# Pre-norm gated attention followed by a routed top-2 mixture of experts

A Trainium2 kernel in Tile, and a series of changes to it. Each change is traced through the code, then its result is given.

For each of eight batches, `attention` normalises 512 tokens as four row tiles. It projects them transposed on the TensorEngine, rotates queries and keys, forms squared-ReLU scores with a relative bias from `bias_sb`, and adds the gated result to the residual. `route` normalises twice, picks the top two experts by softmax probability, and writes the transposed gates to `g_dram`. `experts` runs all eight experts, multiplies each output by its gate broadcast from `g_dram`, and accumulates into `acc`. Batch b + 1 is attended and routed in the code before the experts of batch b. Weights and tables stay in `const`, other SBUF and PSUM tiles rotate through pool slots, and Tile places every semaphore wait and slot release.

## The reference

~~~python
import numpy as np
import jax
import jax.numpy as jnp
def _softmax(x, axis=-1):
    return jax.nn.softmax(x, axis=axis)
def _gelu(x):
    return jax.nn.gelu(x, approximate=True)
def _silu(x):
    return jax.nn.silu(x)
def _sigmoid(x):
    return jax.nn.sigmoid(x)
def _layernorm(x, axis=-1, eps=1e-05):
    m = jnp.mean(x, axis=axis, keepdims=True)
    v = jnp.var(x, axis=axis, keepdims=True)
    return (x - m) / jnp.sqrt(v + eps)
def _scatter_add(tgt, idx, src, axis=0):
    return tgt.at[idx].add(src)
def _segment_sum(src, seg, n):
    return jax.ops.segment_sum(src, seg, n)
kernel_name = 'mk_seq_preln_d1_jaxref_r8_f1b352'
def setup_inputs(seed: int=0):
    np.random.seed(seed)
    _w = jnp.asarray
    def _L0_attn_setup():
        import jax, jax.numpy as jnp
        import numpy as np
        import math
        S = 128
        EPS = 1e-05
        def _rope_seq(x):
            B, L, two, s = x.shape
            half = s // 2
            pos = jnp.arange(L, dtype=jnp.float32)[:, None]
            inv_freq = 10000.0 ** (jnp.arange(half, dtype=jnp.float32) / half)
            sinusoid = pos[..., None] * inv_freq[None, None, :]
            sin = jnp.sin(sinusoid)
            cos = jnp.cos(sinusoid)
            x1, x2 = jnp.split(x, 2, axis=-1)
            return jnp.concatenate([x1 * cos - x2 * sin, x2 * cos + x1 * sin], axis=-1)
        key = jax.random.key(seed)
        ks = jax.random.split(key, 8)
        B, L, D = (8, 128, 128)
        E = 2 * D
        x = jax.random.normal(ks[0], (B, L, D), dtype=jnp.float32)
        g = jnp.ones((1,), dtype=jnp.float32)
        uv_w = jax.random.normal(ks[1], (2 * E + S, D), dtype=jnp.float32) * 0.02
        gamma = jax.random.uniform(ks[2], (2, S), dtype=jnp.float32)
        beta = jax.random.uniform(ks[3], (2, S), dtype=jnp.float32)
        w_rel = jax.random.uniform(ks[4], (2 * L - 1,), dtype=jnp.float32)
        o_w = jax.random.normal(ks[5], (D, E), dtype=jnp.float32) * 0.02
        res_scale = jnp.ones((D,), dtype=jnp.float32)
        return {'x': x, 'g': g, 'uv_w': uv_w, 'gamma': gamma, 'beta': beta, 'w_rel': w_rel, 'o_w': o_w, 'res_scale': res_scale}
    _L0_attn_in = _L0_attn_setup()
    def _L0_ffn_setup():
        import jax, jax.numpy as jnp
        import numpy as np
        B, S, H, F, E, K = (4, 512, 128, 512, 8, 2)
        LN_EPS = 1e-05
        key = jax.random.key(seed)
        kx, kr, k1, k2 = jax.random.split(key, 4)
        x = jax.random.normal(kx, (B, S, H), dtype=jnp.float32)
        gamma = jnp.ones((H,), jnp.float32)
        beta = jnp.zeros((H,), jnp.float32)
        Wr = jax.random.normal(kr, (H, E), jnp.float32) * 0.02
        br = jnp.zeros((E,), jnp.float32)
        W1 = jax.random.normal(k1, (E, H, F), jnp.float32) * (1.0 / np.sqrt(H))
        b1 = jnp.zeros((E, F), jnp.float32)
        W2 = jax.random.normal(k2, (E, F, H), jnp.float32) * (1.0 / np.sqrt(F))
        b2 = jnp.zeros((E, H), jnp.float32)
        return {'x': x, 'gamma': gamma, 'beta': beta, 'Wr': Wr, 'br': br, 'W1': W1, 'b1': b1, 'W2': W2, 'b2': b2}
    _L0_ffn_in = _L0_ffn_setup()
    _d = {'L0_attn_x': _L0_attn_in['x'], 'L0_attn_g': _L0_attn_in['g'], 'L0_attn_uv_w': _L0_attn_in['uv_w'], 'L0_attn_gamma': _L0_attn_in['gamma'], 'L0_attn_beta': _L0_attn_in['beta'], 'L0_attn_w_rel': _L0_attn_in['w_rel'], 'L0_attn_o_w': _L0_attn_in['o_w'], 'L0_attn_res_scale': _L0_attn_in['res_scale'], 'L0_ffn_gamma': _L0_ffn_in['gamma'], 'L0_ffn_beta': _L0_ffn_in['beta'], 'L0_ffn_Wr': _L0_ffn_in['Wr'], 'L0_ffn_br': _L0_ffn_in['br'], 'L0_ffn_W1': _L0_ffn_in['W1'], 'L0_ffn_b1': _L0_ffn_in['b1'], 'L0_ffn_W2': _L0_ffn_in['W2'], 'L0_ffn_b2': _L0_ffn_in['b2']}
    _x0 = _d['L0_attn_x']
    _d['L0_attn_x'] = jax.random.normal(jax.random.fold_in(jax.random.key(seed), 1), (8, 512, 128), dtype=_x0.dtype)
    del _x0
    return _d
def reference(L0_attn_x, L0_attn_g, L0_attn_uv_w, L0_attn_gamma, L0_attn_beta, L0_attn_w_rel, L0_attn_o_w, L0_attn_res_scale, L0_ffn_gamma, L0_ffn_beta, L0_ffn_Wr, L0_ffn_br, L0_ffn_W1, L0_ffn_b1, L0_ffn_W2, L0_ffn_b2):
    def _L0_attn_ref(x, g, uv_w, gamma, beta, w_rel, o_w, res_scale):
        import jax, jax.numpy as jnp
        import numpy as np
        import math
        S = 128
        EPS = 1e-05
        def _rope_seq(x):
            B, L, two, s = x.shape
            half = s // 2
            pos = jnp.arange(L, dtype=jnp.float32)[:, None]
            inv_freq = 10000.0 ** (jnp.arange(half, dtype=jnp.float32) / half)
            sinusoid = pos[..., None] * inv_freq[None, None, :]
            sin = jnp.sin(sinusoid)
            cos = jnp.cos(sinusoid)
            x1, x2 = jnp.split(x, 2, axis=-1)
            return jnp.concatenate([x1 * cos - x2 * sin, x2 * cos + x1 * sin], axis=-1)
        B, L, D = x.shape
        E = (uv_w.shape[0] - S) // 2
        sqrt_s = math.sqrt(S)
        norm = jnp.linalg.norm(x, axis=-1, keepdims=True) * D ** (-0.5)
        xn = x / jnp.maximum(norm, EPS) * g
        uv = jax.nn.silu(xn @ uv_w.T)
        u = uv[..., :E]
        v = uv[..., E:2 * E]
        base = uv[..., 2 * E:]
        base = base[:, :, None, :] * gamma[None, None] + beta
        base = _rope_seq(base)
        q = base[:, :, 0]
        k = base[:, :, 1]
        qk = jnp.einsum('bis,bjs->bij', q, k)
        idx = jnp.arange(L)[None, :] - jnp.arange(L)[:, None] + (L - 1)
        qk = qk + w_rel[idx][None]
        kernel = jnp.square(jax.nn.relu(qk / sqrt_s))
        out = u * jnp.einsum('bij,bje->bie', kernel, v)
        out = out @ o_w.T
        return x * res_scale + out
    def _L0_ffn_ref(x, gamma, beta, Wr, br, W1, b1, W2, b2):
        import jax, jax.numpy as jnp
        import numpy as np
        B, S, H, F, E, K = (4, 512, 128, 512, 8, 2)
        LN_EPS = 1e-05
        residual = x
        mu = jnp.mean(x, axis=-1, keepdims=True)
        var = jnp.var(x, axis=-1, keepdims=True)
        xn = (x - mu) * jax.lax.rsqrt(var + LN_EPS) * gamma + beta
        probs = jax.nn.softmax(xn @ Wr + br, axis=-1)
        scores, idx = jax.lax.top_k(probs, K)
        def expert_fn(w):
            W1_e, b1_e, W2_e, b2_e = w
            return jax.nn.relu(xn @ W1_e + b1_e) @ W2_e + b2_e
        full = jax.lax.map(expert_fn, (W1, b1, W2, b2))
        full = jnp.moveaxis(full, 0, 2)
        c = jnp.einsum('ef,efh->eh', jax.nn.relu(b1), W2) + b2
        c_total = c.sum(axis=0)
        sel_full = jnp.take_along_axis(full, idx[..., None], axis=2)
        c_sel = c[idx]
        output = jnp.sum(scores[..., None] * (sel_full - c_sel + c_total), axis=2)
        return residual + output
    x = L0_attn_x
    x = x + _L0_attn_ref(_layernorm(x, axis=-1), L0_attn_g, L0_attn_uv_w, L0_attn_gamma, L0_attn_beta, L0_attn_w_rel, L0_attn_o_w, L0_attn_res_scale)
    x = x + _L0_ffn_ref(_layernorm(x, axis=-1), L0_ffn_gamma, L0_ffn_beta, L0_ffn_Wr, L0_ffn_br, L0_ffn_W1, L0_ffn_b1, L0_ffn_W2, L0_ffn_b2)
    return x
~~~

## The kernel

This version passes the check below.

~~~python
import math
from contextlib import ExitStack
import numpy as np
import concourse.bass as bass
import concourse.tile as tile
from concourse import mybir
from concourse._compat import with_exitstack
from concourse.masks import make_identity
F32 = mybir.dt.float32
AF = mybir.ActivationFunctionType
ALU = mybir.AluOpType
AX = mybir.AxisListType
PSUM = bass.MemoryType.PSUM
P = 128
@with_exitstack
def preln_attn_moe_kernel(
    ctx: ExitStack,
    tc: tile.TileContext,
    x: bass.AP,
    g: bass.AP,
    uvT: bass.AP,
    gbcols: bass.AP,
    rel: bass.AP,
    owT: bass.AP,
    res_scale: bass.AP,
    fgb: bass.AP,
    wr: bass.AP,
    br: bass.AP,
    w1: bass.AP,
    b1T: bass.AP,
    w2: bass.AP,
    b2T: bass.AP,
    cosT: bass.AP,
    sinT: bass.AP,
    out: bass.AP,
):
    nc = tc.nc
    B, L, D = x.shape
    E = owT.shape[0]
    NE, _, F = w1.shape
    NT = L // P
    NEC = E // P
    NFC = F // P
    BW = 2 * L - P
    EPS = 1e-5
    const = ctx.enter_context(tc.tile_pool(name="const", bufs=1))
    io = ctx.enter_context(tc.tile_pool(name="io", bufs=3))
    work = ctx.enter_context(tc.tile_pool(name="work", bufs=2))
    small = ctx.enter_context(tc.tile_pool(name="small", bufs=3))
    dram = ctx.enter_context(
        tc.tile_pool(name="dram", bufs=2, space=bass.MemoryType.DRAM)
    )
    ps = ctx.enter_context(tc.tile_pool(name="ps", bufs=3, space=PSUM))
    ps_h = ctx.enter_context(tc.tile_pool(name="ps_h", bufs=3, space=PSUM))
    ps_o = ctx.enter_context(tc.tile_pool(name="ps_o", bufs=2, space=PSUM))
    def load_x(b):
        t = io.tile([P, NT, D], F32, tag="x", name=f"x_{b}")
        nc.sync.dma_start(t, x[b].rearrange("(c p) d -> p c d", p=P))
        return t
    xs = {0: load_x(0)}
    uv_sb = const.tile([D, uvT.shape[1]], F32, name="uv_sb")
    nc.sync.dma_start(uv_sb, uvT)
    gb_sb = const.tile([P, 8], F32, name="gb_sb")
    nc.sync.dma_start(gb_sb, gbcols)
    g_sb = const.tile([P, 1], F32, name="g_sb")
    nc.sync.dma_start(g_sb, g.to_broadcast([P, 1]))
    cos_sb = const.tile([P, L], F32, name="cos_sb")
    nc.sync.dma_start(cos_sb, cosT)
    sin_sb = const.tile([P, L], F32, name="sin_sb")
    nc.sync.dma_start(sin_sb, sinT)
    rs_sb = const.tile([P, D], F32, name="rs_sb")
    nc.sync.dma_start(rs_sb, res_scale.to_broadcast([P, D]))
    bias_sb = const.tile([P, BW], F32, name="bias_sb")
    nc.sync.dma_start(bias_sb, rel)
    ow_sb = const.tile([P, NEC, D], F32, name="ow_sb")
    nc.sync.dma_start(ow_sb, owT.rearrange("(c p) d -> p c d", p=P))
    fgb_sb = const.tile([P, 2], F32, name="fgb_sb")
    nc.sync.dma_start(fgb_sb, fgb)
    wr_sb = const.tile([D, NE], F32, name="wr_sb")
    nc.sync.dma_start(wr_sb, wr)
    br_sb = const.tile([P, NE], F32, name="br_sb")
    nc.sync.dma_start(br_sb, br.to_broadcast([P, NE]))
    b1_sb = const.tile([P, NE, NFC], F32, name="b1_sb")
    nc.sync.dma_start(b1_sb, b1T)
    b2_sb = const.tile([P, NE], F32, name="b2_sb")
    nc.sync.dma_start(b2_sb, b2T)
    w1_sb, w2_sb = [], []
    for e in range(NE):
        t1 = const.tile([D, F], F32, name=f"w1_{e}")
        nc.sync.dma_start(t1, w1[e])
        t2 = const.tile([P, NFC, D], F32, name=f"w2_{e}")
        nc.sync.dma_start(t2, w2[e].rearrange("(c p) d -> p c d", p=P))
        w1_sb.append(t1)
        w2_sb.append(t2)
    ident = const.tile([P, P], F32, name="ident")
    make_identity(nc, ident)
    eps_sb = const.tile([P, 1], F32, name="eps_sb")
    nc.vector.memset(eps_sb, EPS)
    desc = const.tile([P, NE], F32, name="desc")
    for e in range(NE):
        nc.vector.memset(desc[:, e : e + 1], float(NE - e))
    rope = []
    for j in range(2):
        gc = const.tile([P, L], F32, name=f"gc_{j}")
        gs = const.tile([P, L], F32, name=f"gs_{j}")
        gb = const.tile([P, L], F32, name=f"gb_{j}")
        tb = work.tile([P, L], F32, tag="rope_t", name=f"rope_tb_{j}")
        nc.vector.tensor_scalar(gc, cos_sb, gb_sb[:, j : j + 1], None, ALU.mult)
        nc.vector.tensor_scalar(gs, sin_sb, gb_sb[:, 2 + j : 3 + j], None, ALU.mult)
        nc.vector.tensor_scalar(tb, cos_sb, gb_sb[:, 4 + j : 5 + j], None, ALU.mult)
        nc.vector.scalar_tensor_tensor(
            gb, sin_sb, gb_sb[:, 6 + j : 7 + j], tb, ALU.mult, ALU.add
        )
        rope.append((gc, gs, gb))
    def squares_summed(src, name):
        sq = work.tile([P, NT, D], F32, tag="sq", name=f"sq_{name}")
        nc.gpsimd.tensor_tensor(sq, src, src, ALU.mult)
        ss = small.tile([P, NT], F32, tag="ss", name=f"ss_{name}")
        nc.vector.tensor_reduce(ss, sq, AX.X, ALU.add)
        return ss
    def layernorm(dst, src, name):
        mean = small.tile([P, NT], F32, tag="mean", name=f"mean_{name}")
        nc.vector.tensor_reduce(mean, src, AX.X, ALU.add)
        nc.vector.tensor_scalar(mean, mean, 1.0 / D, None, ALU.mult)
        for c in range(NT):
            nc.vector.tensor_scalar(
                dst[:, c, :], src[:, c, :], mean[:, c : c + 1], None, ALU.subtract
            )
        rstd = squares_summed(dst, name)
        nc.scalar.activation(rstd, rstd, AF.Sqrt, bias=eps_sb, scale=1.0 / D)
        nc.vector.reciprocal(rstd, rstd)
        for c in range(NT):
            nc.vector.tensor_scalar(
                dst[:, c, :], dst[:, c, :], rstd[:, c : c + 1], None, ALU.mult
            )
    def transposed(src, name):
        pt = ps.tile([P, L], F32, tag="ps", name=f"pt_{name}")
        for c in range(NT):
            nc.tensor.transpose(pt[:, c * P : (c + 1) * P], src[:, c, :], ident)
        return pt
    def attention(b):
        x_t = xs.pop(b)
        if b + 1 < B:
            xs[b + 1] = load_x(b + 1)
        xl = work.tile([P, NT, D], F32, tag="xl", name=f"xl_{b}")
        layernorm(xl, x_t, f"a{b}")
        nrm = squares_summed(xl, f"n{b}")
        nc.scalar.activation(nrm, nrm, AF.Sqrt, scale=1.0 / D)
        nc.vector.tensor_scalar(nrm, nrm, EPS, None, ALU.max)
        nc.vector.reciprocal(nrm, nrm)
        xn = work.tile([P, NT, D], F32, tag="xn", name=f"xn_{b}")
        for c in range(NT):
            nc.vector.tensor_scalar(
                xn[:, c, :], xl[:, c, :], nrm[:, c : c + 1], g_sb, ALU.mult, ALU.mult
            )
        xr = work.tile([P, NT, D], F32, tag="xr", name=f"xr_{b}")
        nc.gpsimd.tensor_tensor(
            xr, xl, rs_sb.unsqueeze(1).to_broadcast([P, NT, D]), ALU.mult
        )
        nc.gpsimd.tensor_tensor(xr, xr, x_t, ALU.add)
        pt = transposed(xn, f"a{b}")
        xnT = work.tile([P, L], F32, tag="xnT", name=f"xnT_{b}")
        nc.vector.tensor_copy(xnT, pt)
        def projected(col, dst, name):
            pp = ps.tile([P, L], F32, tag="ps", name=name)
            nc.tensor.matmul(
                pp, uv_sb[:, col : col + P], xnT, start=True, stop=True
            )
            nc.scalar.activation(dst, pp, AF.Silu)
        bT = work.tile([P, L], F32, tag="bT", name=f"bT_{b}")
        projected(2 * E, bT, f"pb_{b}")
        bsT = work.tile([P, L], F32, tag="bsT", name=f"bsT_{b}")
        projected(2 * E + P, bsT, f"pbs_{b}")
        v = work.tile([P, NT, E], F32, tag="v", name=f"v_{b}", bufs=1)
        for h in range(NT // 2):
            pv = ps.tile([P, 2, E], F32, tag="ps", name=f"pv_{b}_{h}")
            for c in range(2):
                at = (2 * h + c) * P
                nc.tensor.matmul(
                    pv[:, c, :],
                    xnT[:, at : at + P],
                    uv_sb[:, E : 2 * E],
                    start=True,
                    stop=True,
                )
            nc.scalar.activation(v[:, 2 * h : 2 * h + 2, :], pv, AF.Silu)
        u = work.tile([P, NEC, L], F32, tag="u", name=f"u_{b}", bufs=1)
        for c in range(NEC):
            projected(c * P, u[:, c, :], f"pu_{b}_{c}")
        qk = []
        for j, eng in ((0, nc.vector), (1, nc.gpsimd)):
            gc, gs, gb = rope[j]
            t = work.tile([P, L], F32, tag="rope_t", name=f"rope_t_{b}_{j}")
            r = work.tile([P, L], F32, tag=f"rope_{j}", name=f"rope_{b}_{j}")
            eng.tensor_tensor(r, bT, gc, ALU.mult)
            eng.tensor_tensor(t, bsT, gs, ALU.mult)
            eng.tensor_tensor(r, r, t, ALU.add)
            eng.tensor_tensor(r, r, gb, ALU.add)
            qk.append(r)
        q, k = qk
        kern = work.tile([P, NT, L], F32, tag="kern", name=f"kern_{b}", bufs=1)
        for jt in range(NT):
            psc = ps.tile([P, L], F32, tag="ps", name=f"psc_{b}_{jt}")
            nc.tensor.matmul(
                psc, k[:, jt * P : (jt + 1) * P], q, start=True, stop=True
            )
            at = L - P - jt * P
            t = work.tile([P, L], F32, tag="sc", name=f"sc_{b}_{jt}")
            nc.vector.tensor_tensor(t, psc, bias_sb[:, at : at + L], ALU.add)
            nc.vector.scalar_tensor_tensor(
                kern[:, jt, :], t, 0.0, t, ALU.max, ALU.mult
            )
        ua = work.tile([P, NEC, L], F32, tag="ua", name=f"ua_{b}", bufs=1)
        for c in range(NEC):
            pav = ps.tile([P, L], F32, tag="ps", name=f"pav_{b}_{c}")
            for jt in range(NT):
                nc.tensor.matmul(
                    pav,
                    v[:, jt, c * P : (c + 1) * P],
                    kern[:, jt, :],
                    start=(jt == 0),
                    stop=(jt == NT - 1),
                )
            nc.vector.scalar_tensor_tensor(
                ua[:, c, :], pav, 1.0 / P, u[:, c, :], ALU.mult, ALU.mult
            )
        po = ps.tile([P, NT, D], F32, tag="ps", name=f"pout_{b}")
        for it in range(NT):
            for c in range(NEC):
                nc.tensor.matmul(
                    po[:, it, :],
                    ua[:, c, it * P : (it + 1) * P],
                    ow_sb[:, c, :],
                    start=(c == 0),
                    stop=(c == NEC - 1),
                )
        x1 = work.tile([P, NT, D], F32, tag="x1", name=f"x1_{b}")
        nc.vector.tensor_tensor(x1, po, xr, ALU.add)
        return x1
    def route(b, x1):
        res = work.tile([P, NT, D], F32, tag="res", name=f"res_{b}")
        layernorm(res, x1, f"r{b}")
        xn = work.tile([P, NT, D], F32, tag="fxn", name=f"fxn_{b}")
        layernorm(xn, res, f"f{b}")
        nc.gpsimd.tensor_tensor(res, res, x1, ALU.add)
        pt = transposed(xn, f"f{b}")
        xT = work.tile([P, L], F32, tag="fxT", name=f"fxT_{b}")
        nc.vector.tensor_scalar(
            xT, pt, fgb_sb[:, 0:1], fgb_sb[:, 1:2], ALU.mult, ALU.add
        )
        pl = ps.tile([P, NT, NE], F32, tag="ps", name=f"pl_{b}")
        for c in range(NT):
            nc.tensor.matmul(
                pl[:, c, :], xT[:, c * P : (c + 1) * P], wr_sb, start=True, stop=True
            )
        def wide(name):
            return small.tile([P, NT, NE], F32, tag=name, name=f"{name}_{b}")
        def narrow(name):
            return small.tile([P, NT], F32, tag=name, name=f"{name}_{b}")
        def over_experts(t):
            return t.unsqueeze(2).to_broadcast([P, NT, NE])
        def over_tokens(t):
            return t.unsqueeze(1).to_broadcast([P, NT, NE])
        p = wide("probs")
        nc.vector.tensor_tensor(p, pl, over_tokens(br_sb), ALU.add)
        m = narrow("lmax")
        nc.vector.tensor_reduce(m, p, AX.X, ALU.max)
        nc.vector.tensor_tensor(p, p, over_experts(m), ALU.subtract)
        nc.scalar.activation(p, p, AF.Exp)
        s = narrow("lsum")
        nc.vector.tensor_reduce(s, p, AX.X, ALU.add)
        nc.vector.reciprocal(s, s)
        nc.vector.tensor_tensor(p, p, over_experts(s), ALU.mult)
        def first_max(t, name):
            m = narrow(f"{name}_m")
            nc.vector.tensor_reduce(m, t, AX.X, ALU.max)
            one = wide(f"{name}_one")
            nc.vector.tensor_tensor(one, t, over_experts(m), ALU.is_equal)
            nc.vector.tensor_tensor(one, one, over_tokens(desc), ALU.mult)
            at = narrow(f"{name}_at")
            nc.vector.tensor_reduce(at, one, AX.X, ALU.max)
            nc.vector.tensor_tensor(one, one, over_experts(at), ALU.is_equal)
            return one
        one1 = first_max(p, "top1")
        rest = wide("rest")
        nc.vector.scalar_tensor_tensor(rest, one1, -2.0, p, ALU.mult, ALU.add)
        one2 = first_max(rest, "top2")
        gate = wide("gate")
        nc.vector.tensor_tensor(gate, one1, one2, ALU.add)
        nc.vector.tensor_tensor(gate, gate, p, ALU.mult)
        pg = ps.tile([P, L], F32, tag="ps", name=f"pg_{b}")
        for c in range(NT):
            nc.tensor.transpose(pg[:NE, c * P : (c + 1) * P], gate[:, c, :], ident)
        gT = work.tile([NE, L], F32, tag="gT", name=f"gT_{b}")
        nc.vector.tensor_copy(gT, pg[:NE, :])
        g_dram = dram.tile([NE, L], F32, tag="g_dram", name=f"g_dram_{b}")
        nc.sync.dma_start(g_dram, gT)
        return xT, gT, g_dram, res
    def own_terms():
        rb1 = const.tile([P, NE, NFC], F32, name="rb1")
        nc.vector.tensor_scalar(rb1, b1_sb, 0.0, None, ALU.max)
        pc = ps.tile([P, NE], F32, tag="ps", name="pc")
        for e in range(NE):
            for c in range(NFC):
                nc.tensor.matmul(
                    pc[:, e : e + 1],
                    w2_sb[e][:, c, :],
                    rb1[:, e, c : c + 1],
                    start=(c == 0),
                    stop=(c == NFC - 1),
                )
        cT = const.tile([P, NE], F32, name="cT")
        nc.vector.tensor_tensor(cT, pc, b2_sb, ALU.add)
        tot = const.tile([P, 1], F32, name="c_total")
        nc.vector.tensor_reduce(tot, cT, AX.X, ALU.add)
        dT = const.tile([P, NE], F32, name="dT")
        nc.vector.tensor_tensor(dT, b2_sb, cT, ALU.subtract)
        nc.vector.tensor_scalar(dT, dT, tot, None, ALU.add)
        pd = ps.tile([P, P], F32, tag="ps", name="pd")
        nc.tensor.transpose(pd[:NE, :], dT, ident)
        d = const.tile([NE, P], F32, name="d_sb")
        nc.vector.tensor_copy(d, pd[:NE, :])
        return d
    def experts(b, xT, gT, g_dram, res):
        acc = work.tile([P, L], F32, tag="acc", name=f"acc_{b}")
        pd = ps.tile([P, L], F32, tag="ps", name=f"pdt_{b}")
        nc.tensor.matmul(pd, d_sb, gT, start=True, stop=True)
        nc.vector.tensor_copy(acc, pd)
        for e in range(NE):
            gate_b = io.tile([P, L], F32, tag="gate_b", name=f"gate_b_{b}_{e}", bufs=4)
            nc.sync.dma_start(gate_b, g_dram[e : e + 1, :].to_broadcast([P, L]))
            h = work.tile([P, NFC, L], F32, tag="h", name=f"h_{b}_{e}")
            for c in range(NFC):
                ph = ps_h.tile([P, L], F32, tag="ph", name=f"ph_{b}_{e}_{c}")
                nc.tensor.matmul(
                    ph, w1_sb[e][:, c * P : (c + 1) * P], xT, start=True, stop=True
                )
                nc.scalar.activation(
                    h[:, c, :], ph, AF.Relu, bias=b1_sb[:, e, c : c + 1]
                )
            po = ps_o.tile([P, L], F32, tag="po", name=f"po_{b}_{e}")
            for c in range(NFC):
                nc.tensor.matmul(
                    po,
                    w2_sb[e][:, c, :],
                    h[:, c, :],
                    start=(c == 0),
                    stop=(c == NFC - 1),
                )
            t = work.tile([P, L], F32, tag="gated", name=f"gated_{b}_{e}")
            nc.vector.tensor_tensor(t, po, gate_b, ALU.mult)
            nc.gpsimd.tensor_tensor(acc, acc, t, ALU.add)
        py = ps.tile([P, NT, D], F32, tag="ps", name=f"py_{b}")
        for c in range(NT):
            nc.tensor.transpose(py[:, c, :], acc[:, c * P : (c + 1) * P], ident)
        y = io.tile([P, NT, D], F32, tag="y", name=f"y_{b}")
        nc.vector.tensor_tensor(y, py, res, ALU.add)
        nc.sync.dma_start(out[b].rearrange("(c p) d -> p c d", p=P), y)
    routed = route(0, attention(0))
    d_sb = own_terms()
    for b in range(B):
        ahead = route(b + 1, attention(b + 1)) if b + 1 < B else None
        experts(b, *routed)
        routed = ahead
def _rope_tables(L, S):
    half = S // 2
    inv_freq = (10000.0 ** (np.arange(half) / half)).astype(np.float32)
    angle = np.arange(L, dtype=np.float32)[None, :] * inv_freq[:, None]
    cos = np.cos(angle.astype(np.float64)).astype(np.float32)
    sin = np.sin(angle.astype(np.float64)).astype(np.float32)
    return np.concatenate([cos, cos]), np.concatenate([-sin, sin])
def kernel(
    L0_attn_x,
    L0_attn_g,
    L0_attn_uv_w,
    L0_attn_gamma,
    L0_attn_beta,
    L0_attn_w_rel,
    L0_attn_o_w,
    L0_attn_res_scale,
    L0_ffn_gamma,
    L0_ffn_beta,
    L0_ffn_Wr,
    L0_ffn_br,
    L0_ffn_W1,
    L0_ffn_b1,
    L0_ffn_W2,
    L0_ffn_b2,
):
    import concourse.bacc as bacc
    from concourse.bass_utils import run_bass_kernel_spmd
    B, L, D = L0_attn_x.shape
    S = L0_attn_gamma.shape[1]
    E = (L0_attn_uv_w.shape[0] - S) // 2
    NE, F = L0_ffn_b1.shape
    swap = np.r_[S // 2 : S, 0 : S // 2]
    uvT = np.asarray(L0_attn_uv_w).T
    gamma, beta = np.asarray(L0_attn_gamma).T, np.asarray(L0_attn_beta).T
    at = np.arange(P)[:, None] - np.arange(2 * L - P)[None, :] + 2 * L - 1 - P
    at = np.minimum(at, L0_attn_w_rel.shape[0] - 1)
    cos, sin = _rope_tables(L, S)
    arrays = {
        "x": L0_attn_x,
        "g": np.reshape(L0_attn_g, (1, 1)),
        "uvT": np.concatenate([uvT, uvT[:, 2 * E :][:, swap]], 1),
        "gbcols": np.concatenate([gamma, gamma[swap], beta, beta[swap]], 1),
        "rel": np.asarray(L0_attn_w_rel)[at],
        "owT": np.asarray(L0_attn_o_w).T,
        "res_scale": np.reshape(L0_attn_res_scale, (1, D)),
        "fgb": np.stack([L0_ffn_gamma, L0_ffn_beta], 1),
        "wr": L0_ffn_Wr,
        "br": np.reshape(L0_ffn_br, (1, NE)),
        "w1": L0_ffn_W1,
        "b1T": np.reshape(L0_ffn_b1, (NE, F // P, P)).transpose(2, 0, 1),
        "w2": L0_ffn_W2,
        "b2T": np.asarray(L0_ffn_b2).T,
        "cosT": cos,
        "sinT": sin,
    }
    arrays = {f"in_{n}": np.ascontiguousarray(a) for n, a in arrays.items()}
    nc = bacc.Bacc("TRN2", target_bir_lowering=False, num_devices=1)
    args = [
        nc.dram_tensor(n, a.shape, mybir.dt.from_np(a.dtype), kind="ExternalInput").ap()
        for n, a in arrays.items()
    ]
    args.append(nc.dram_tensor("out_x", (B, L, D), F32, kind="ExternalOutput").ap())
    with tile.TileContext(nc) as tc:
        preln_attn_moe_kernel(tc, *args)
    r = run_bass_kernel_spmd(nc, [arrays], core_ids=[0])
    return r.results[0]["out_x"]
~~~

## The check

Each version is built for the chip and then run in the instruction-level simulator with its race detector on. The run must end, and the outputs must be finite and agree with the reference within bounds. A version can fail by a data race (a PSUM bank conflict among them), a semaphore race, a deadlock, NaN or inf, wrong values, a read of memory that it has not written, or a refusal by the build. The simulator fills memory that was never written with NaN and refuses most reads of bytes that still belong to an earlier tile. Tile gives a tile its slot at its first write; tiles of one tag take their slots in the order in which the code first writes them, while other ready work may be reordered; a deadlock over slots is found when the kernel is built.

## Change 1, to the kernel above

~~~diff
--- before.py
+++ after.py
@@ -71,7 +71,9 @@
     rs_sb = const.tile([P, D], F32, name="rs_sb")
     nc.sync.dma_start(rs_sb, res_scale.to_broadcast([P, D]))
     bias_sb = const.tile([P, BW], F32, name="bias_sb")
-    nc.sync.dma_start(bias_sb, rel)
+    nc.sync.dma_start(
+        bias_sb, bass.AP(tensor=rel.tensor, offset=P - 1, ap=[[-1, P], [1, BW]])
+    )
     ow_sb = const.tile([P, NEC, D], F32, name="ow_sb")
     nc.sync.dma_start(ow_sb, owT.rearrange("(c p) d -> p c d", p=P))
     fgb_sb = const.tile([P, 2], F32, name="fgb_sb")
~~~

The load of `bias_sb` now reads `rel` through a hand-built access pattern that starts at element P - 1, steps back one element per partition and forward one per column. Two things are to be checked: whether element P - 1 - p + c of the flat `rel` array the host builds is the bias that `bias_sb[p, c]` must hold, and whether every such run of BW elements stays inside the intended data.

The host fills row p from `at = np.arange(P)[:, None] - np.arange(2 * L - P)[None, :] + 2 * L - 1 - P`, so `rel[p, c]` is w_rel at index 895 + p - c, which `np.minimum` caps at 254, the last of its 255 entries. This is the value `bias_sb[p, c]` must hold. Rows have 896 elements. While 127 - p + c is below 896 it lies in row 0, where the index before the cap is 768 + p - c, 127 short.

Partition 0 reads elements 127 to 1022 of 128 * 896 = 114688, so no run leaves the array. Every run but that of partition 127 crosses into row 1, where the index jumps from 0 to 896, capped to 254.

Both are faults of value, and values are compared only after a build. The build must first compile `bias_sb, bass.AP(tensor=rel.tensor, offset=P - 1, ap=[[-1, P], [1, BW]])` as a DMA. Its source lies in DRAM, and dim 0, the outermost, takes 128 steps of -1; only a later dim may step backwards there. This load cannot be compiled, so the build ends at it.

Verdict: the build refuses it.

Result: the version was refused by the build.

~~~text
ValueError: I-93: neuron-cc cannot compile the DMA traced at kernel.py:74. Its source access pattern on in_rel is [[-1, 128], [1, 896]] ([step, count] in elements, after Bass reshaped it to match the other side), starting at element 127. Dim 0 has a step of -1, and only a later dim may step backwards through DRAM. Issue one DMA for each step of dim 0, or copy in forward order and reorder afterwards (a matmul with a flipped identity reverses the partitions of finite values).
  line 431, in kernel: r = run_bass_kernel_spmd(nc, [arrays], core_ids=[0])
~~~

## Change 2, to the kernel above

~~~diff
--- before.py
+++ after.py
@@ -144,7 +144,10 @@
             xs[b + 1] = load_x(b + 1)
         xl = work.tile([P, NT, D], F32, tag="xl", name=f"xl_{b}")
         layernorm(xl, x_t, f"a{b}")
-        nrm = squares_summed(xl, f"n{b}")
+        sq = work.tile([P, NT, D], F32, tag="sq", name=f"sq_{b}", bufs=1)
+        nc.gpsimd.tensor_tensor(sq, xl, xl, ALU.mult)
+        nrm = small.tile([P, NT], F32, tag="nrm", name=f"nrm_{b}")
+        nc.vector.tensor_reduce(nrm, sq, AX.X, ALU.add)
         nc.scalar.activation(nrm, nrm, AF.Sqrt, scale=1.0 / D)
         nc.vector.tensor_scalar(nrm, nrm, EPS, None, ALU.max)
         nc.vector.reciprocal(nrm, nrm)
~~~

The second sum of squares in `attention` is written out in place of `squares_summed`, with a `sq` tile asked for with bufs=1 and its result in a new tag `nrm`. Two things are to be checked: whether tag `sq` has consistent slots when `squares_summed` asks for the pool's two and `attention` for one, and whether each `nrm` slot is reused only after its last reader.

`squares_summed` asks for `sq = work.tile([P, NT, D], F32, tag="sq", name=f"sq_{name}")` without a count, so there tag `sq` has the two slots of `tc.tile_pool(name="work", bufs=2)`. In `attention(0)`, `layernorm(xl, x_t, f"a{b}")` runs that line first, for batch 0. The next statement asks the same pool for `tag="sq", name=f"sq_{b}", bufs=1`. Both tiles are 4 * 128 * 4 = 2048 bytes per partition, so size is not in dispute. But the tiles of one tag share one set of slots in a pool, and that set cannot have two members for one request and one for the other. The slots of `sq` are not consistent.

Tag `nrm` has three slots in `small`. The reduce writes it, Sqrt, max and reciprocal rework it in place, and the loop writing `xn` reads it last. Batch 3 is the first that has to take a slot used before, and a slot's release follows that loop. This place holds, but tracing stops earlier, at the second request for `sq` in batch 0.

Verdict: the build refuses it.

Result: the version was refused by the build.

~~~text
AssertionError: In a pool, same tags must have the same bufs, align_bytes and offset, but bufs 1 != 2 or align_bytes 32 != 32 or offset None != None for sq
  line 431, in kernel: preln_attn_moe_kernel(tc, *args)
  line 362, in preln_attn_moe_kernel: routed = route(0, attention(0))
  line 147, in attention: sq = work.tile([P, NT, D], F32, tag="sq", name=f"sq_{b}", bufs=1)
~~~

## Change 3, to the kernel above

~~~diff
--- before.py
+++ after.py
@@ -50,8 +50,8 @@
     dram = ctx.enter_context(
         tc.tile_pool(name="dram", bufs=2, space=bass.MemoryType.DRAM)
     )
-    ps = ctx.enter_context(tc.tile_pool(name="ps", bufs=3, space=PSUM))
-    ps_h = ctx.enter_context(tc.tile_pool(name="ps_h", bufs=3, space=PSUM))
+    ps = ctx.enter_context(tc.tile_pool(name="ps", bufs=4, space=PSUM))
+    ps_h = ctx.enter_context(tc.tile_pool(name="ps_h", bufs=2, space=PSUM))
     ps_o = ctx.enter_context(tc.tile_pool(name="ps_o", bufs=2, space=PSUM))
     def load_x(b):
         t = io.tile([P, NT, D], F32, tag="x", name=f"x_{b}")
~~~

The pool `ps` goes from three buffers to four and the pool `ps_h` from three to two. Two things are to be checked: whether the slots of `ps`, `ps_h` and `ps_o` together fit the eight PSUM banks, and whether with two `ph` slots each matmul in `experts` takes a slot only after the Relu activation has read its earlier tile.

Each partition has eight PSUM banks of 2 KiB, as the Trainium skill's page "PSUM — Partial Sum Buffer" states. The largest tiles of tag `ps` are [P, L], [P, 2, E] and [P, NT, D] in F32, all 512 * 4 = 2048 bytes, so a slot is one bank. Each pool has a single tag: `ps` takes four banks, `ph` two and `po` two. The sum is 4 + 2 + 2 = 8, the same total as 3 + 3 + 2, and it fits.

Each expert writes four `ph` tiles, and each has one reader, the activation `h[:, c, :], ph, AF.Relu, bias=b1_sb[:, e, c : c + 1]`. The matmul for c = 2 takes the slot of c = 0, whose release depends on that activation, so it waits for it. The activation needs no later `ph`. It needs a slot of `h`, freed by the `po` matmuls two experts back. Those need a `po` slot, freed by an earlier `nc.vector.tensor_tensor(t, po, gate_b, ALU.mult)`. Every wait points to earlier work, so no circle closes.

Verdict: it passes the check.

Result: the version passed the check.

## Change 4, to the kernel above

~~~diff
--- before.py
+++ after.py
@@ -171,7 +171,7 @@
         projected(2 * E, bT, f"pb_{b}")
         bsT = work.tile([P, L], F32, tag="bsT", name=f"bsT_{b}")
         projected(2 * E + P, bsT, f"pbs_{b}")
-        v = work.tile([P, NT, E], F32, tag="v", name=f"v_{b}", bufs=1)
+        v = work.tile([P, NT, E], F32, tag="v", name=f"v_{b}")
         for h in range(NT // 2):
             pv = ps.tile([P, 2, E], F32, tag="ps", name=f"pv_{b}_{h}")
             for c in range(2):
@@ -184,7 +184,7 @@
                     stop=True,
                 )
             nc.scalar.activation(v[:, 2 * h : 2 * h + 2, :], pv, AF.Silu)
-        u = work.tile([P, NEC, L], F32, tag="u", name=f"u_{b}", bufs=1)
+        u = work.tile([P, NEC, L], F32, tag="u", name=f"u_{b}")
         for c in range(NEC):
             projected(c * P, u[:, c, :], f"pu_{b}_{c}")
         qk = []
@@ -198,7 +198,7 @@
             eng.tensor_tensor(r, r, gb, ALU.add)
             qk.append(r)
         q, k = qk
-        kern = work.tile([P, NT, L], F32, tag="kern", name=f"kern_{b}", bufs=1)
+        kern = work.tile([P, NT, L], F32, tag="kern", name=f"kern_{b}")
         for jt in range(NT):
             psc = ps.tile([P, L], F32, tag="ps", name=f"psc_{b}_{jt}")
             nc.tensor.matmul(
@@ -210,7 +210,7 @@
             nc.vector.scalar_tensor_tensor(
                 kern[:, jt, :], t, 0.0, t, ALU.max, ALU.mult
             )
-        ua = work.tile([P, NEC, L], F32, tag="ua", name=f"ua_{b}", bufs=1)
+        ua = work.tile([P, NEC, L], F32, tag="ua", name=f"ua_{b}")
         for c in range(NEC):
             pav = ps.tile([P, L], F32, tag="ps", name=f"pav_{b}_{c}")
             for jt in range(NT):
@@ -293,9 +293,11 @@
             nc.tensor.transpose(pg[:NE, c * P : (c + 1) * P], gate[:, c, :], ident)
         gT = work.tile([NE, L], F32, tag="gT", name=f"gT_{b}")
         nc.vector.tensor_copy(gT, pg[:NE, :])
-        g_dram = dram.tile([NE, L], F32, tag="g_dram", name=f"g_dram_{b}")
-        nc.sync.dma_start(g_dram, gT)
-        return xT, gT, g_dram, res
+        gflat = work.tile([1, NE, L], F32, tag="gflat", name=f"gflat_{b}", bufs=1)
+        nc.sync.dma_start(gflat, gT)
+        gate_b = work.tile([P, NE, L], F32, tag="gate_b", name=f"gate_b_{b}")
+        nc.gpsimd.partition_broadcast(gate_b, gflat)
+        return xT, gT, gate_b, res
     def own_terms():
         rb1 = const.tile([P, NE, NFC], F32, name="rb1")
         nc.vector.tensor_scalar(rb1, b1_sb, 0.0, None, ALU.max)
@@ -321,14 +323,12 @@
         d = const.tile([NE, P], F32, name="d_sb")
         nc.vector.tensor_copy(d, pd[:NE, :])
         return d
-    def experts(b, xT, gT, g_dram, res):
+    def experts(b, xT, gT, gate_b, res):
         acc = work.tile([P, L], F32, tag="acc", name=f"acc_{b}")
         pd = ps.tile([P, L], F32, tag="ps", name=f"pdt_{b}")
         nc.tensor.matmul(pd, d_sb, gT, start=True, stop=True)
         nc.vector.tensor_copy(acc, pd)
         for e in range(NE):
-            gate_b = io.tile([P, L], F32, tag="gate_b", name=f"gate_b_{b}_{e}", bufs=4)
-            nc.sync.dma_start(gate_b, g_dram[e : e + 1, :].to_broadcast([P, L]))
             h = work.tile([P, NFC, L], F32, tag="h", name=f"h_{b}_{e}")
             for c in range(NFC):
                 ph = ps_h.tile([P, L], F32, tag="ph", name=f"ph_{b}_{e}_{c}")
@@ -348,7 +348,7 @@
                     stop=(c == NFC - 1),
                 )
             t = work.tile([P, L], F32, tag="gated", name=f"gated_{b}_{e}")
-            nc.vector.tensor_tensor(t, po, gate_b, ALU.mult)
+            nc.vector.tensor_tensor(t, po, gate_b[:, e, :], ALU.mult)
             nc.gpsimd.tensor_tensor(acc, acc, t, ALU.add)
         py = ps.tile([P, NT, D], F32, tag="ps", name=f"py_{b}")
         for c in range(NT):
~~~

Tiles `v`, `u`, `kern` and `ua` take the pool's two buffers, and the gates reach all partitions through `gflat` and `partition_broadcast` instead of `g_dram` and per-expert loads. Two things are to be checked: whether all SBUF pools, with `gflat` and the wider `gate_b`, fit in a partition, and whether the DMA from `gT` puts expert e's row where `gate_b[:, e, :]` reads it.

A [P, L] or [P, NT, D] tile is 2 KiB per partition. In `work`, eighteen tags of that size with two slots each, from `rope_t` to `gated`, take 72 KiB, and `h` takes 2 * 8 = 16. With two slots, `v`, `u` and `ua` take 8 each and `kern` 16, together 40. `gate_b` is 8 * 512 * 4 = 16 KiB twice, 32. `gflat` has one row, but its 16 KiB are reserved on every partition. The pool needs 72 + 16 + 40 + 32 + 16 = 176 KiB.

`io` holds `x` and `y`, 3 * 2 KiB each, so 12. `const` holds 32 KiB of `w1_` and `w2_` tiles, 12 of rope tables and about 13.5 of the rest, some 57.5. The Trainium skill's page "SBUF — State Buffer" gives about 208 KiB usable per partition. That leaves about 138 for `work`, which asks for 176.

The gate rows are in order: `nc.sync.dma_start(gflat, gT)` copies partition e of `gT` to elements e * 512 onward, where `gate_b[:, e, :]` looks. The pool still cannot be allocated.

Verdict: the build refuses it.

Result: the version was refused by the build.

~~~text
ValueError: Not enough space for pool "work" with 176 kb per partition, max_allocated=0 in MemoryType.SB. There was 138.25 kb per partition left
  Pool allocated at kernel.py:48
  line 428, in kernel: preln_attn_moe_kernel(tc, *args)
~~~

## Change 5, on top of change 3

~~~diff
--- before.py
+++ after.py
@@ -112,26 +112,24 @@
             gb, sin_sb, gb_sb[:, 6 + j : 7 + j], tb, ALU.mult, ALU.add
         )
         rope.append((gc, gs, gb))
-    def squares_summed(src, name):
-        sq = work.tile([P, NT, D], F32, tag="sq", name=f"sq_{name}")
-        nc.gpsimd.tensor_tensor(sq, src, src, ALU.mult)
-        ss = small.tile([P, NT], F32, tag="ss", name=f"ss_{name}")
-        nc.vector.tensor_reduce(ss, sq, AX.X, ALU.add)
-        return ss
     def layernorm(dst, src, name):
-        mean = small.tile([P, NT], F32, tag="mean", name=f"mean_{name}")
-        nc.vector.tensor_reduce(mean, src, AX.X, ALU.add)
-        nc.vector.tensor_scalar(mean, mean, 1.0 / D, None, ALU.mult)
+        st = small.tile([P, NT, 6], F32, tag="bn_st", name=f"st_{name}")
+        mv = small.tile([P, NT, 2], F32, tag="bn_mv", name=f"mv_{name}")
+        for c in range(NT):
+            nc.vector.bn_stats(st[:, c, :], src[:, c, :])
+        for c in range(NT):
+            nc.vector.bn_aggr(mv[:, c, :], st[:, c, :])
+        rstd = small.tile([P, NT], F32, tag="rstd", name=f"rstd_{name}")
+        nc.scalar.activation(rstd, mv[:, :, 1], AF.Sqrt, bias=eps_sb)
+        nc.vector.reciprocal(rstd, rstd)
         for c in range(NT):
             nc.vector.tensor_scalar(
-                dst[:, c, :], src[:, c, :], mean[:, c : c + 1], None, ALU.subtract
-            )
-        rstd = squares_summed(dst, name)
-        nc.scalar.activation(rstd, rstd, AF.Sqrt, bias=eps_sb, scale=1.0 / D)
-        nc.vector.reciprocal(rstd, rstd)
-        for c in range(NT):
-            nc.vector.tensor_scalar(
-                dst[:, c, :], dst[:, c, :], rstd[:, c : c + 1], None, ALU.mult
+                dst[:, c, :],
+                src[:, c, :],
+                mv[:, c, 0:1],
+                rstd[:, c : c + 1],
+                ALU.subtract,
+                ALU.mult,
             )
     def transposed(src, name):
         pt = ps.tile([P, L], F32, tag="ps", name=f"pt_{name}")
@@ -144,7 +142,10 @@
             xs[b + 1] = load_x(b + 1)
         xl = work.tile([P, NT, D], F32, tag="xl", name=f"xl_{b}")
         layernorm(xl, x_t, f"a{b}")
-        nrm = squares_summed(xl, f"n{b}")
+        sq = work.tile([P, NT, D], F32, tag="sq", name=f"sq_{b}", bufs=1)
+        nc.gpsimd.tensor_tensor(sq, xl, xl, ALU.mult)
+        nrm = small.tile([P, NT], F32, tag="nrm", name=f"nrm_{b}")
+        nc.vector.tensor_reduce(nrm, sq, AX.X, ALU.add)
         nc.scalar.activation(nrm, nrm, AF.Sqrt, scale=1.0 / D)
         nc.vector.tensor_scalar(nrm, nrm, EPS, None, ALU.max)
         nc.vector.reciprocal(nrm, nrm)
@@ -321,14 +322,12 @@
         d = const.tile([NE, P], F32, name="d_sb")
         nc.vector.tensor_copy(d, pd[:NE, :])
         return d
-    def experts(b, xT, gT, g_dram, res):
+    def experts(b, xT, gT, gate_b, res):
         acc = work.tile([P, L], F32, tag="acc", name=f"acc_{b}")
         pd = ps.tile([P, L], F32, tag="ps", name=f"pdt_{b}")
         nc.tensor.matmul(pd, d_sb, gT, start=True, stop=True)
         nc.vector.tensor_copy(acc, pd)
         for e in range(NE):
-            gate_b = io.tile([P, L], F32, tag="gate_b", name=f"gate_b_{b}_{e}", bufs=4)
-            nc.sync.dma_start(gate_b, g_dram[e : e + 1, :].to_broadcast([P, L]))
             h = work.tile([P, NFC, L], F32, tag="h", name=f"h_{b}_{e}")
             for c in range(NFC):
                 ph = ps_h.tile([P, L], F32, tag="ph", name=f"ph_{b}_{e}_{c}")
~~~

`layernorm` takes its statistics from `bn_stats` and `bn_aggr`, `attention` computes its own `sq` and `nrm`, and `experts` takes `gate_b` as a parameter instead of loading it. Two things are to be checked: whether `mv` holds the mean and biased variance in the columns read, and whether what `route` returns as `gate_b` can be multiplied with `po` as expert e's gate on every partition.

`bn_aggr` fills two columns of `mv` for each row tile. The closing loop subtracts `mv[:, c, 0:1]` as the mean, and the root takes `mv[:, :, 1]` with `bias=eps_sb` and no 1 / D, as a variance already divided by D requires. `sq` now has a single requester, so its one slot is consistent. The columns are read in that one sense throughout, and values are compared only after a build.

`route` ends with `return xT, gT, g_dram, res`, and the call is `experts(b, *routed)`. The third value binds to the parameter `gate_b`, so inside `experts` that name is `g_dram`, a [NE, L] tile from `tc.tile_pool(name="dram", bufs=2, space=bass.MemoryType.DRAM)`. At batch 0, expert 0, `nc.vector.tensor_tensor(t, po, gate_b, ALU.mult)` hands this DRAM tile to the VectorEngine as an input. The Trainium skill's page "SBUF — State Buffer" says engine ports reach SBUF, while HBM is reached over the AXI fabric by the DMA engines. The operand is illegal.

Its shape is a second fault: all eight gate rows, an outer dim of 8 against the 128 partitions of `po`. An operand outside engine memory is inadmissible whatever its shape, so the memory space decides first.

Verdict: the build refuses it.

Result: the version was refused by the build.

~~~text
AssertionError: assertion failed: matches!(ap.space(py)?, MemoryType::SB | MemoryType::PSUM)
  line 427, in kernel: preln_attn_moe_kernel(tc, *args)
  line 362, in preln_attn_moe_kernel: experts(b, *routed)
  line 350, in experts: nc.vector.tensor_tensor(t, po, gate_b, ALU.mult)
~~~

## Change 6, on top of change 3

~~~diff
--- before.py
+++ after.py
@@ -112,22 +112,15 @@
             gb, sin_sb, gb_sb[:, 6 + j : 7 + j], tb, ALU.mult, ALU.add
         )
         rope.append((gc, gs, gb))
-    def squares_summed(src, name):
-        sq = work.tile([P, NT, D], F32, tag="sq", name=f"sq_{name}")
-        nc.gpsimd.tensor_tensor(sq, src, src, ALU.mult)
-        ss = small.tile([P, NT], F32, tag="ss", name=f"ss_{name}")
-        nc.vector.tensor_reduce(ss, sq, AX.X, ALU.add)
-        return ss
     def layernorm(dst, src, name):
-        mean = small.tile([P, NT], F32, tag="mean", name=f"mean_{name}")
-        nc.vector.tensor_reduce(mean, src, AX.X, ALU.add)
-        nc.vector.tensor_scalar(mean, mean, 1.0 / D, None, ALU.mult)
-        for c in range(NT):
-            nc.vector.tensor_scalar(
-                dst[:, c, :], src[:, c, :], mean[:, c : c + 1], None, ALU.subtract
-            )
-        rstd = squares_summed(dst, name)
-        nc.scalar.activation(rstd, rstd, AF.Sqrt, bias=eps_sb, scale=1.0 / D)
+        st = small.tile([P, NT, 6], F32, tag="bn_st", name=f"st_{name}")
+        mv = small.tile([P, NT, 2], F32, tag="bn_mv", name=f"mv_{name}")
+        for c in range(NT):
+            nc.vector.bn_stats(st[:, c, :], src[:, c, :])
+        for c in range(NT):
+            nc.vector.bn_aggr(mv[:, c, :], st[:, c, :])
+        rstd = small.tile([P, NT], F32, tag="rstd", name=f"rstd_{name}")
+        nc.scalar.activation(rstd, mv[:, :, 1], AF.Sqrt, bias=eps_sb)
         nc.vector.reciprocal(rstd, rstd)
         for c in range(NT):
             nc.vector.tensor_scalar(
@@ -144,7 +137,10 @@
             xs[b + 1] = load_x(b + 1)
         xl = work.tile([P, NT, D], F32, tag="xl", name=f"xl_{b}")
         layernorm(xl, x_t, f"a{b}")
-        nrm = squares_summed(xl, f"n{b}")
+        sq = work.tile([P, NT, D], F32, tag="sq", name=f"sq_{b}", bufs=1)
+        nc.gpsimd.tensor_tensor(sq, xl, xl, ALU.mult)
+        nrm = small.tile([P, NT], F32, tag="nrm", name=f"nrm_{b}")
+        nc.vector.tensor_reduce(nrm, sq, AX.X, ALU.add)
         nc.scalar.activation(nrm, nrm, AF.Sqrt, scale=1.0 / D)
         nc.vector.tensor_scalar(nrm, nrm, EPS, None, ALU.max)
         nc.vector.reciprocal(nrm, nrm)
@@ -404,7 +400,7 @@
         "g": np.reshape(L0_attn_g, (1, 1)),
         "uvT": np.concatenate([uvT, uvT[:, 2 * E :][:, swap]], 1),
         "gbcols": np.concatenate([gamma, gamma[swap], beta, beta[swap]], 1),
-        "rel": np.asarray(L0_attn_w_rel)[at],
+        "rel": np.asarray(L0_attn_w_rel)[at][::-1],
         "owT": np.asarray(L0_attn_o_w).T,
         "res_scale": np.reshape(L0_attn_res_scale, (1, D)),
         "fgb": np.stack([L0_ffn_gamma, L0_ffn_beta], 1),
~~~

`layernorm` takes its statistics from `bn_stats` and `bn_aggr`, `attention` computes its own `sq` and `nrm`, and the host reverses the rows of `rel`. Two things are to be checked: whether `dst` holds the centred `src` when the closing `tensor_scalar` loop multiplies it by `rstd`, and whether row p of `rel` carries the bias of the key token that partition p of `psc` holds.

In the new `layernorm`, `src` is read by `nc.vector.bn_stats(st[:, c, :], src[:, c, :])`, `st` goes into `mv`, and `mv[:, :, 1]` becomes `rstd`. The closing loop is the only instruction that writes `dst`, and its operands are `dst[:, c, :], dst[:, c, :], rstd[:, c : c + 1], None, ALU.mult`: `dst` is also its input. The version it starts from filled `dst` with a subtract loop first. The first call is `layernorm(xl, x_t, f"a{b}")` in `attention(0)`, right after `xl` is requested. At c = 0 the VectorEngine reads 128 floats per partition of batch 0's `xl` that no instruction has written. A chip would be wrong too, since `x_t` reaches `xl` only through `rstd`.

Partition p of `psc` holds key token jt * 128 + p and needs w_rel at index 895 + p - c, capped at 254, in column c of `bias_sb`. After `[::-1]`, row p carries the bias of 127 - p, a second fault. The add to `psc` depends on `q` and `k`, hence on `xn` and `xl`, so the unwritten read of `xl` comes first.

Verdict: it reads memory that it has not written, or goes out of bounds.

Result: the version read memory that it had not written, or went out of bounds.

~~~text
RuntimeError: Attempt to read data for sbuf tensor xl_0_172 (id: 48) accessed memory that's uninitialized
~~~
